# A change to a kernel

A Trainium2 kernel in raw Bass. Each change is traced through the code before it is run; then its result is given, and at the end why.

## The inputs

The reference program's inputs, by name, type and shape:

~~~text
L0_attn_x: float32 [32, 256, 128]
L0_attn_w_qkv: float32 [384, 128]
L0_attn_b_qkv: float32 [384]
L0_attn_w1_write: float32 [64, 128]
L0_attn_w2_write: float32 [64, 128]
L0_attn_w1_read: float32 [64, 128]
L0_attn_w2_read: float32 [64, 128]
L0_attn_w_out: float32 [128, 128]
L0_attn_b_out: float32 [128]
L0_attn_decay_logits: float32 [16]
L0_attn_bias_scale: float32 [16]
L0_ffn_Wg: float32 [128, 8]
L0_ffn_W1: float32 [8, 128, 256]
L0_ffn_W2: float32 [8, 128, 256]
L0_ffn_W3: float32 [8, 256, 128]
L0_c: float32 [32, 128]
L0_wmod: float32 [128, 768]
~~~

## The kernel

This version passes the check below. Parts that the changes do not touch are left out, as marked.

~~~python
import concourse.bass as bass
from concourse import mybir
from contextlib import ExitStack
fp32 = mybir.dt.float32
f32r = mybir.dt.float32r
bf16 = mybir.dt.bfloat16
i32 = mybir.dt.int32
u32 = mybir.dt.uint32
ALU = mybir.AluOpType
ACT = mybir.ActivationFunctionType
AX = mybir.AxisListType
P = 128
NB, T, D = 32, 256, 128
H, DH, PD = 16, 8, 4
NT = T // P
E, HF = 8, 256
NS, NR = 6, 6
# ... lines 18 to 25 left out
DIMS = NS * DH
LINES = NS * NR
PEAK0 = DIMS + LINES
TOP = PEAK0 + 3
MR = P // 2
INC = MR + LINES
LW = T + P
# ... lines 33 to 37 left out
        self.sem, self.per = sem, per
def wait(eng, signal, batch, k=None):
# ... lines 40 to 44 left out
JOBS = [
# ... lines 46 to 48 left out
    (3, 0, "attnT", -1, 1), (3, 1, "kq", 3, 0),
# ... lines 50 to 59 left out
def span(start, count):
    return slice(start, start + count) if isinstance(start, int) else bass.ds(start, count)
def one(batch):
    return span(batch, 1)
def live(batch):
    return not isinstance(batch, int) or 0 <= batch < NB
FILL = {(-3, 0, 1): [("norm", 0)], (-3, 1, 0): [("lines", 0)], (-3, 3, 1): [("kq", 0), ("v", 0)], (-3, 4, 1): [("norm", 1)],
        (-3, 7, 2): [("lineT", 0)],
        (-2, 0, 1): [("lines", 1)], (-2, 3, 1): [("kq", 1), ("v", 1)], (-2, 4, 1): [("norm", 2)], (-2, 7, 2): [("lineT", 1)],
        (-1, 0, 1): [("lines", 2)], (-1, 3, 1): [("kq", 2)], (-1, 4, 1): [("norm", 3)], (-1, 6, 1): [("max0", 0)],
# ... lines 70 to 85 left out
def build(nc, x, w_qkv, b_qkv, w1_write, w2_write, w1_read, w2_read, w_out, b_out,
          decay_logits, bias_scale, Wg, W1, W2, W3, c, wmod, out):
    with ExitStack() as whole:
# ... lines 89 to 109 left out
        QF = [queries[:, n] for n in range(2)]
# ... lines 111 to 117 left out
        dim_rows = [nc.dram_tensor(f"dim_rows{n}", (2, DIMS, H, T), bf16).ap() for n in range(3)]
        line_rows = [nc.dram_tensor(f"line_rows{n}", (2, LINES, H, LW), bf16).ap() for n in range(3)]
# ... lines 120 to 141 left out
        KT = [a(f"KT{n}", [P, H, T], bf16) for n in range(2)]
        KI = a("KI", [P, H, T], bf16)
        QI = a("QI", [P, H, T], bf16)
        VP = [a(f"VP{n}", [P, NT, H, 32]) for n in range(2)]
# ... lines 146 to 152 left out
def setup(nc, stack, sem, sb, v):
    x, mod, ident = v["x"], v["mod"], v["ident"]
    w_proj, decay = v["w_proj"], v["decay"]
    with stack:
# ... lines 157 to 190 left out
        with nc.Block() as block:
            @block.sync
            def _(sp):
                sp.dma_start(wq_raw[:], v["w_qkv"].rearrange("(m p) d -> p m d", p=P)).then_inc(ld_w, 16)
                for n, w in enumerate(("w1_write", "w1_read", "w2_write", "w2_read")):
                    sp.dma_start(wl_raw[:, n, :], v[w]).then_inc(ld_w, 16)
                for half in range(2):
                    for u in range(2):
                        c0 = half * 64 + u * 32
                        sp.dma_start(wo_raw[:, c0:c0 + 32].rearrange("o (j m) -> o j m", j=2),
                                     v["w_out"][:, half * 64:half * 64 + 64].rearrange("o (j u m) -> o u j m", u=2, j=2)[:, u])\
                          .then_inc(ld_w, 16)
                for n in range(8):
                    k = NB * NT // 8
                    sp.dma_start(v["x_all"][:, n * k * D:(n + 1) * k * D].rearrange("p (n d) -> p n d", d=D), xd[:, n * k:(n + 1) * k, :]).then_inc(ld_x, 16)
                sp.wait_ge(ld_x, 128)
            @block.gpsimd
            def _(pool):
# ... lines 209 to 257 left out
                for m in range(2):
                    step(nc.gpsimd.memset(v["KT"][m][64:96].rearrange("p h t -> p (h t)").bitcast(u32), ones_pair))
                    step(nc.gpsimd.memset(pairs(v["KT"][m])[0:PEAK0, :, P // 2:P], 0))
# ... lines 261 to 315 left out
            def _(dve):
# ... lines 317 to 321 left out
                for m in range(2):
                    nc.vector.memset(pairs(v["QF"][m])[0:PEAK0, :, 0:P // 2], 0)
# ... lines 324 to 375 left out
def attend(nc, whole, stack, sb, sem, signal, v):
    x_all, mod, ident = v["x_all"], v["mod"], v["ident"]
    run, onesb, trib, xg = v["run"], v["onesb"], v["trib"], v["xg"]
    dim_rows, line_rows = v["dim_rows"], v["line_rows"]
# ... lines 380 to 382 left out
    with stack.enter_context(ExitStack()):
        a = lambda name, shape, dt=fp32: sb(stack, name, shape, dt)
        KT, QF, KI, QI, VP = v["KT"], v["QF"], v["KI"], v["QI"], v["VP"]
# ... lines 386 to 412 left out
        PT = [a(f"PT{n}", [P, 6 * P]) for n in range(4)]
# ... lines 414 to 454 left out
        rows_loaded = [signal(f"rows_loaded{n}", 64) for n in range(2)]
        lines_loaded = [signal(f"lines_loaded{n}", 32) for n in range(2)]
        pre_ready, maxed = signal("pre_ready", 8), signal("maxed", 8)
# ... lines 458 to 461 left out
        sc_ready, exped, pv_ready = (signal(n, 8) for n in ("sc_ready", "exped", "pv_ready"))
# ... lines 463 to 480 left out
            .rearrange("p k (t x) -> p k t x", t=NT)[:, :, :, 0:2 * triple]
        def diagonal(bank_pair, n):
            return bank_pair[:, n, :].rearrange("p (t k) -> p t k", t=2)[:, :, 0:P]
        def seeded(p):
            return sc[:, 1024 * (p % 2):1024 * (p % 2) + 512].rearrange("p (n t k) -> p n t k", n=2, t=NT)
        def across(p):
            return sc[:, 512 + 256 * (p % 2):768 + 256 * (p % 2)].rearrange("p (n k) -> p n k", n=2)
        def from_first(weights, p, n):
            blocks = weights[:].rearrange("p (g k) -> p g k", g=6)
            return blocks[:, 2 * n:5 + n:4 - n, :] if p % 2 == 0 else blocks[:, n:3 + 2 * n:2 + n, :]
        def from_second(weights, p, n):
            blocks = weights[:].rearrange("p (g k) -> p g k", g=6)
            return blocks[:, 2 * n + 1, :] if p % 2 == 0 else blocks[:, 3 + 2 * n, :]
        def outer_products(eng, ops, jb):
            wait(eng, used["lines"], jb)
            wait(eng, crossed, jb - 1)
            settle(eng, outer_settled)
            for n in range(2):
                p1 = lines[:, n].rearrange("p t (i h) -> p t i h", h=H)
                p2 = lines[:, 2 + n].rearrange("p t (j h) -> p t j h", h=H)
                for t in range(NT):
                    last = ops.tensor_tensor(
                        outer[:, NT * n + t].rearrange("p (i j) h -> p i j h", i=PD),
                        p1[:, t].unsqueeze(2).broadcast_to([P, PD, PD, H]), p2[:, t].unsqueeze(1).broadcast_to([P, PD, PD, H]),
                        ALU.mult)
            last.then_inc(outered.sem, 1)
        def crosses(eng, ops, jb):
            wait(eng, outered, jb)
            wait(eng, squares, jb - 1)
            wait(eng, line_turn, jb - 1)
            by_kind = outer[:].rearrange("p (k t) f h -> p k t f h", k=2)
            ops.tensor_tensor(cross_first, by_kind[:, :, :, 1:4, :], by_kind[:, :, :, 4:13:4, :], ALU.subtract)
            for r, (f0, f1) in enumerate(((11, 14), (13, 7), (6, 9))):
                last = ops.tensor_tensor(cross_last[:, :, :, r, :], by_kind[:, :, :, f0, :], by_kind[:, :, :, f1, :], ALU.subtract)
            last.then_inc(crossed.sem, 1)
        def line_values(eng, ops, jb):
            wait(eng, root_squared, jb)
            a0, a1 = newton
            ops.tensor_tensor(a1[:], a0[:], norm_half[:], ALU.mult).then_inc(newton_step.sem, 1)
            wait(eng, newton_step, jb, 1)
            ops.tensor_tensor(a0[:], a1[:], three_halves[:].unsqueeze(2).broadcast_to([P, KT2, H]), ALU.add)\
              .then_inc(newton_step.sem, 1)
            wait(eng, newton_step, jb, 2)
            ops.tensor_tensor(a1[:], a0[:], root[:], ALU.mult).then_inc(newton_step.sem, 1)
            wait(eng, newton_step, jb, 3)
            ops.tensor_tensor(a0[:], a1[:], v["line_scale"][:], ALU.mult).then_inc(newton_step.sem, 1)
            wait(eng, newton_step, jb, 4)
            wait(eng, ready["lineT"], jb - 1)
            ops.tensor_tensor(line_tok[:].rearrange("p (k t) r h -> p k t r h", k=2),
                                    cross_all.rearrange("p k t (r h) -> p k t r h", h=H),
                                    a0[:].rearrange("p (k t) h -> p k t h", k=2).unsqueeze(3).broadcast_to([P, 2, NT, 6, H]), ALU.mult)\
              .then_inc(line_turn.sem, 1)
        def pad(eng, kind, group):
            _, rows = nc.values_load_multi_w_load_instructions(
                pad_at[0:1, group[0]:group[-1] + 1], engines=[kind], min_val=0, max_val=E * CAP - P,
                skip_runtime_bounds_check_because="the rows are worked out from counts on the chip and bounded there")
            for e, row in zip(group, rows):
                eng.dma_start(xg[span(row, P), :], pads[:, e, :]).then_inc(padded, 16)
        with nc.Block() as block:
            @block.sync
            def _(sp):
                def hold(signal, batch, k=None):
                    wait(sp, signal, batch, k)
                    settle(sp, sp_settled)
                def slots(rows):
                    return rows.rearrange("(s r) h t -> (r h) s t", s=NS)
                def spread(dst, parts, kq, done):
                    for s0, count, part in COMP_K if kq == 0 else COMP_Q:
                        src = parts[:, part:part + 1].broadcast_to([parts.shape[0], count, parts.shape[2]]) if kq == 0 else parts[:, 0:count]
                        sp.dma_start(dst[:, s0:s0 + count], src).then_inc(done, 16)
                def store_dims(jb):
                    for half in range(2):
                        hold(rows_loaded[half], jb - 3)
                    hold(dim_low, jb)
                    for kq in range(2):
                        spread(slots(dim_rows[jb % 3][kq]), dim_part[:, :, kq], kq, dims_stored.sem)
                def store_lines(jb):
                    for half in range(2):
                        hold(rows_loaded[half], jb - 3)
                        hold(lines_loaded[half], jb - 3)
# ... lines 561 to 576 stand in the diff
                    heads, done = slice(8 * half, 8 * half + 8), lines_loaded[half].sem
                    for kq, tile in ((0, KI), (1, QI)):
                        sp.dma_start(tile[MR:INC, heads, :], line_rows[jb % 3][kq, :, heads, 0:T]).then_inc(done, 16)
                def load_peaks(jb, par, half):
# ... lines 581 to 598 stand in the diff
                for n, w in enumerate(("W1", "W2")):
                    sp.dma_start(w_raw[:, :, n, :], v[w].rearrange("e p h -> p e h")).then_inc(v["w_loaded"], 16)
                sp.dma_start(v["w3"][:], v["W3"].rearrange("e (m p) d -> p e m d", p=P)).then_inc(v["w_loaded"], 16)
                sp.wait_ge(v["mod_stored"], 16)
                sp.wait_ge(init, 1)
                iterations(sp, body)
                sp.dma_start(xg[E * CAP:XROWS, :].rearrange("(n p) d -> p n d", p=P), pads[:, 8:16, :]).then_inc(padded, 16)
                sp.wait_ge(pads_known, 1)
                pad(sp, mybir.EngineType.SP, range(0, 4))
                sp.wait_ge(padded, 16 * (E + 1))
            @block.tensor
            def _(pe):
                def incidences(b, p):
                    if p % 4 == 0:
                        wait(pe, lines_loaded[p // 4], b)
                    wait(pe, exped, b, p - 1)
                    for n in range(2):
                        h = 2 * p + n
                        for t in range(NT):
                            blk = slice(t * P, (t + 1) * P)
                            last = nc.tensor.matmul(seeded(p)[:, n, t, :], KI[0:INC, h, blk], QI[0:INC, h, blk],
                                                    start=n == 0 and t == 0, stop=True, skip_group_check=True)
                    last.then_inc(inc_ready.sem, 1)
                def scores(b, par, p):
                    wait(pe, weighed, b, p + 1)
                    wait(pe, exped, b, p)
                    if p % 4 == 0:
                        wait(pe, peak_loaded[p // 4], b)
                    for n in range(2):
                        h = 2 * p + n
                        first, second = slice(0, P), slice(P, T)
                        nc.tensor.matmul(seeded(p)[:, n, 0, :], KT[par][0:TOP, h, first], QF[par][0:TOP, h, first], start=False, stop=True,
                                         skip_group_check=True)
                        nc.tensor.matmul(across(p)[:, n, :], KT[par][0:TOP, h, first], QF[par][0:TOP, h, second], start=True, stop=True)
                        last = nc.tensor.matmul(seeded(p)[:, n, 1, :], KT[par][0:TOP, h, second], QF[par][0:TOP, h, second],
                                                start=False, stop=True, skip_group_check=True)
                    last.then_inc(sc_ready.sem, 1)
                def prescores(b, par, p):
                    if p % 4 == 0:
                        wait(pe, rows_loaded[p // 4], b)
                    wait(pe, maxed, b, p)
                    for n in range(2):
                        h = 2 * p + n
                        nc.tensor.matmul(pre[:, n, 0:P], QF[par][0:DIMS + LINES, h, 0:P], KT[par][0:DIMS + LINES, h, 0:P], start=True, stop=False)
                        nc.tensor.matmul(pre[:, n, P:3 * P], QF[par][0:DIMS + LINES, h, P:T], KT[par][0:DIMS + LINES, h, :], start=False, stop=False)
                        last = nc.tensor.matmul(diagonal(pre, n), identb[:], causal[:].unsqueeze(1).broadcast_to([P, 2, P]),
                                                start=False, stop=True)
                    last.then_inc(pre_ready.sem, 1)
                def values_out(b, par, p):
                    if p == 0:
                        wait(pe, used["v"], b)
                    if p % 4 == 0:
                        wait(pe, head_out, b, p // 4)
                    wait(pe, exped, b, p + 3)
                    quad = p % 2
                    heads = [(32 * k, 2 * (p + 2 * (k // 2)) + k % 2, k % 2, PT[(p + 2 * (k // 2)) % 4]) for k in range(4)]
                    for row, h, n, weights in heads:
                        nc.tensor.matmul(pv[row:row + 32, quad, :].rearrange("p (g q) -> p g q", g=2), VP[par][:, 0, h, :],
                                         from_first(weights, p, n), start=True, stop=False)
                    for row, h, n, weights in heads:
                        last = nc.tensor.matmul(pv[row:row + 32, quad, P:T] if quad == 0 else pv[row:row + 32, quad, 0:P],
                                                VP[par][:, 1, h, :], from_second(weights, p, n), start=False, stop=True)
                    last.then_inc(pv_ready.sem, 2)
                def job(name, jb):
                    par = jb % 2
                    if (was := before(name, jb)) is not None:
                        wait(pe, used[was[0]], was[1])
                    B = bank[BANK[name]]
                    if name == "norm":
                        wait(pe, normed, jb)
                        for t in range(NT):
                            last = nc.tensor.transpose(B[:, t * P:(t + 1) * P], xhat[:, t, :], ident[:])
                    elif name == "kq":
                        wait(pe, used["norm"], jb)
                        for n in range(2):
                            last = nc.tensor.matmul(B[:, n * T:(n + 1) * T], w_proj[:, n * D:(n + 1) * D], hT[par][:, 1:T + 1],
                                                    start=True, stop=True)
                    elif name == "lines":
                        wait(pe, used["norm"], jb)
                        for t in range(NT):
# ... lines 679 to 713 left out
                    elif name == "res":
                        wait(pe, used["out"], jb)
                        for t in range(NT):
                            blk = slice(t * P, (t + 1) * P)
# ... lines 718 to 773 left out
            def _(dve):
                def body(b, par):
                    for p in range(8):
# ... lines 777 to 789 left out
                        if live(pb):
                            half, i = pp // 4, 2 * (pp % 4)
                            wait(dve, pre_ready, pb, pp + 1)
# ... lines 793 to 956 left out
            def _(act):
                def evacuate(name, jb, par):
                    B = bank[BANK[name]]
                    wait(act, ready[name], jb)
                    done = used[name].sem
                    if name == "norm":
                        wait(act, ready["v"], jb - 2)
                        nc.scalar.activation(hT[par][:, 1:T + 1], B[:, 0:T], ACT.Identity, bias=mod[:, 0, one(jb)],
                                             scale=mod[:, 1, one(jb)]).then_inc(done, 1)
                    elif name == "kq":
# ... lines 967 to 970 left out
                        last.then_inc(done, 1)
                    elif name == "lineT":
                        wait(act, line_low, jb - 1)
                        nc.scalar.activation(line_val[:].rearrange("p (n k) -> p n k", n=2)[:, :, 0:T],
                                             B[0:6 * H, :].rearrange("p (n k) -> p n k", n=2), ACT.Copy).then_inc(done, 1)
                    elif name == "lines":
                        wait(act, outered, jb - 1)
                        nc.scalar.activation(lines[:], B[:, :].rearrange("p (t s i) -> p s t i", t=NT, s=4), ACT.Copy).then_inc(done, 1)
                    elif name == "v":
                        wait(act, pv_ready, jb - 2)
                        nc.scalar.activation(VP[par][:, :, :, 0:DH], B[:, 0:T].rearrange("p (t h d) -> p t h d", t=NT, d=DH),
                                             ACT.Copy).then_inc(done, 1)
                    elif name[:-1] == "max":
                        half = int(name[-1])
                        wait(act, peak_loaded[half], jb - 1)
                        nc.scalar.activation(peakT[half][:], B[0:24, 0:T], ACT.Copy, scale=-1.0).then_inc(done, 1)
                    elif name == "attnT":
                        nc.scalar.activation(attnT[:], B[:, 0:T], ACT.Copy).then_inc(done, 1)
                    elif name == "out":
                        wait(act, ready["res"], jb - 1)
                        nc.scalar.activation(yT[:], B[:, 0:T], ACT.Identity, bias=v["gate_bias"][:, one(jb)],
                                             scale=mod[:, 2, one(jb)]).then_inc(done, 1)
                    elif name == "norm2":
                        wait(act, ready["back"], jb - 1)
                        nc.scalar.activation(h2T[:], B[:, 0:T], ACT.Identity, bias=mod[:, 3, one(jb)],
                                             scale=mod[:, 4, one(jb)]).then_inc(done, 1)
                    elif name == "back":
                        wait(act, scattered, jb - 2)
                        nc.scalar.activation(stage[par][:, :, :, 0:D], B[:, 0:T].rearrange("p (t d) -> p t d", t=NT).unsqueeze(2)
                                             .broadcast_to([P, NT, 2, D]), ACT.Copy).then_inc(done, 1)
# ... lines 1001 to 1005 left out
                def exponentials(b, p):
                    wait(act, sc_ready, b, p + 1)
                    wait(act, pv_ready, b, (-2, 0, 0, 0, 2, 4, 4, 4)[p])
                    window = slice(6 * P * (p % 2), 6 * P * (p % 2) + 6 * P)
# ... lines 1010 to 1015 left out
                def body(b, par):
                    for p in range(8):
# ... lines 1018 to 1046 left out
                        if p == 3 and live(b + 3):
                            wait(act, used["kq"], b + 3)
# ... lines 1049 to 1075 left out
                def weights_first(e):
                    if e == 0:
                        act.wait_ge(v["w_loaded"], 16 * 3)
                        wait(act, sc_ready, NB - 1)
                        wait(act, pre_ready, NB - 1)
                    nc.scalar.activation(w_hi[:, e, :], w_lo[:, e, :].bitcast(fp32), ACT.Copy).then_inc(w_high, 1)
                def normalise(jb, rs, nb, xhat, read, done):
# ... lines 1083 to 1087 left out
                    last.then_inc(done.sem, 1)
# ... lines 1089 to 1094 left out
            def _(pool):
# ... lines 1096 to 1150 left out
                def inverse_std(jb, var, mv, ve, nm, stepped, rs, done, nb, shift, last_read):
# ... lines 1152 to 1157 left out
                    nc.gpsimd.tensor_tensor(rs[:], ve[:], v["neg_half"][:], ALU.pow).then_inc(done.sem, 1)
                    wait(pool, done, jb)
# ... lines 1160 to 1204 left out
def experts(nc, whole, sb, sem, signal, v):
# ... lines 1206 to 1209 left out
    with whole.enter_context(ExitStack()) as stack:
# ... lines 1211 to 1250 left out
        def quarter(c):
            return c // 4, slice(4 * (c % 4), 4 * (c % 4) + 4)
        def eighth(o):
            return slice(o % 2 * QN // 2, (o % 2 + 1) * QN // 2)
# ... lines 1255 to 1258 left out
        with nc.Block() as block:
            @block.sync
            def _(sp):
                def body(i, count):
                    for r in range(count):
                        row, = known(mybir.EngineType.SP, row_i, one(tile_at(i, r)), XROWS - P)
                        if not (isinstance(i, int) and i == 0):
                            wait(sp, y_sent[r % 8], i - 1, 16 * (r // 8 + 1))
                        sp.dma_start(xt[r][:], xg[span(row, P), :]).then_inc(x_loaded[r].sem, 16)
                tiles(sp, body)
                for n in range(8):
                    sp.wait_ge(y_sent[n].sem, 16 * (TILES // 8))
                for o in range(8):
                    sp.dma_start(ya[o // 2][:, eighth(o)], yab_rows[0, :, o * QN // 2:(o + 1) * QN // 2]).then_inc(y_loaded[o], 16)
                for c in range(16):
                    q, n = quarter(c)
                    wait(sp, summed_odd if c % 2 else summed, c // 2)
                    sp.dma_start(outd[:, 2 * c:2 * c + 2], ya[q][:, n].rearrange("p (b t) d -> p b t d", t=NT)).then_inc(stored, 16)
                sp.wait_ge(stored, 16 * 16)
# ... lines 1278 to 1444 left out
~~~

## The check

Each version is built for the chip and then run in the instruction-level simulator with its race detector on. The run must end, and the outputs must be finite and agree with the reference within bounds. A version can fail by a data race, a semaphore race, a deadlock, NaN or inf, wrong values, a read of memory that it has not written, or a refusal by the build. The simulator fills memory that was never written with NaN and refuses most reads of bytes that still belong to an earlier tile. The race detector takes semaphore waits and drains, with what follows from them, as order. Queue order serves between TensorE's matmuls and transposes, except in the row-tile case below; on another engine it does not order a compute instruction's write after an earlier compute instruction's read, whatever the distance. It also counts as data races, when nothing orders them, two engines on one PSUM bank and 32-partition quadrant, reads included; two matmuls from different row tiles of one tiling mode into one bank and quadrant; and two Pool instructions in which different Q7 cores both read or both write the same 16 partitions, the cores being counted from each operand's start partition. A wait on an engine's compute instruction covers its earlier compute instructions. Most reads of SBUF or PSUM bytes last written under another tensor's name are refused, padding included.

## Change 1, to the kernel above

~~~diff
--- before.py
+++ after.py
@@ -561,16 +561,20 @@
                     hold(line_low, jb)
                     for kq in range(2):
                         spread(slots(line_rows[jb % 3][kq]), line_part[:, :, kq * LW:(kq + 1) * LW], kq, lines_stored.sem)
-                def load_rows(jb, par, half):
+                def load_dims(jb, par, half):
                     hold(dims_stored, jb)
+                    hold(sc_ready, jb - 2, 4 * half + 4)
+                    hold(pre_ready, jb - 1, 4 * half + 1)
+                    heads = slice(8 * half, 8 * half + 8)
+                    for kq, tile in ((0, KT[par]), (1, QF[par])):
+                        sp.dma_start(tile[0:DIMS, heads, :], dim_rows[jb % 3][kq, :, heads, :]).then_inc(rows_loaded[half].sem, 16)
+                def load_decayed(jb, par, half):
                     hold(lines_stored, jb)
                     hold(sc_ready, jb - 2, 4 * half + 4)
-                    hold(pre_ready, jb - 1, 4 * half + 1)
-                    heads, done = slice(8 * half, 8 * half + 8), rows_loaded[half].sem
+                    heads = slice(8 * half, 8 * half + 8)
                     for kq, tile in ((0, KT[par]), (1, QF[par])):
-                        sp.dma_start(tile[0:DIMS, heads, :], dim_rows[jb % 3][kq, :, heads, :]).then_inc(done, 16)
-                        sp.dma_start(tile[DIMS:DIMS + LINES, heads, kq * P:kq * P + P],
-                                     line_rows[jb % 3][kq, :, heads, T:LW]).then_inc(done, 16)
+                        sp.dma_start(tile[DIMS:PEAK0, heads, kq * P:kq * P + P], line_rows[jb % 3][kq, :, heads, T:LW])\
+                          .then_inc(rows_loaded[half].sem, 16)
                 def load_lines(jb, half):
                     hold(lines_stored, jb)
                     hold(inc_ready, jb - 1, 4 * half + 4)
@@ -581,18 +585,22 @@
                     hold(used[f"max{half}"], jb)
                     sp.dma_start(QF[par][PEAK0:TOP, 8 * half:8 * half + 8, :], peakT[half][:]).then_inc(peak_loaded[half].sem, 16)
                 def body(b, par):
+                    if live(b + 1):
+                        load_dims(b + 1, 1 - par, 1)
+                        load_decayed(b + 1, 1 - par, 1)
                     if live(b):
                         load_peaks(b, par, 1)
                     if live(b + 1):
-                        load_rows(b + 1, 1 - par, 1)
                         load_lines(b + 1, 0)
                     if live(b + 2):
                         store_lines(b + 2)
+                        load_dims(b + 2, par, 0)
                     if live(b + 1):
                         load_peaks(b + 1, 1 - par, 0)
+                    if live(b + 2):
+                        load_decayed(b + 2, par, 0)
+                    if live(b + 1):
                         load_lines(b + 1, 1)
-                    if live(b + 2):
-                        load_rows(b + 2, par, 0)
                     if live(b + 3):
                         store_dims(b + 3)
                 w_raw = v["w_lo"][:].bitcast(fp32).rearrange("p e (n h) -> p e n h", n=2)
~~~

### Trace

1. The diff, hunk by hunk.
   - Hunk 1 splits `load_rows` in two. `load_dims` writes `KT[par]`/`QF[par]` rows 0:48 from `dim_rows[jb % 3]`. `load_decayed` writes rows 48:84, 128 columns, from `line_rows[jb % 3]`. Both increment `rows_loaded[half]`. `load_dims` holds `dims_stored`, `sc_ready`, `pre_ready`; `load_decayed` holds `lines_stored`, `sc_ready`, without `pre_ready`.
   - Hunk 2 reorders the SP body: half 1 of batch b+1 moves ahead of `load_peaks(b, par, 1)`. `load_dims(b + 2, par, 0)` moves ahead of `load_peaks(b + 1, 1 - par, 0)`. `load_decayed(b + 2, par, 0)` moves ahead of `load_lines(b + 1, 1)`.

2. Constants. `DIMS` = 6·8 = 48, `LINES` = 36, `PEAK0` = 84, `TOP` = 87. `DIMS:PEAK0` equals the removed `DIMS:DIMS + LINES`. Columns are `kq * P:kq * P + P`: KT takes 0:128, QF takes 128:256. The source `T:LW` is 256:384, also 128 wide. Each DMA keeps its shape and stays between DRAM and SBUF, on the SP queue, with no cast. Legality closes on those slices.

3. Semaphore count. Per half and batch, `load_dims` issues two DMAs of 16 and `load_decayed` two of 16, giving 64. `signal(f"rows_loaded{n}", 64)` matches. Could PE pass with only the dims landed? `wait(pe, rows_loaded[p // 4], b)` carries no k and asks for the whole batch's 64; the dims give 32. The Trainium skill, on DMA semaphores, warns that two DMAs sharing a semaphore may fill each other's count; that matters only if batch jb+1's increments can mix with batch jb's.

4. Can they mix, given that `load_decayed` lacks `pre_ready`? `load_dims(jb, ., half)` holds `pre_ready, jb - 1, 4 * half + 1`. That comes from `prescores(jb-1, 4*half)`, whose PE wait on the full `rows_loaded[half]` of jb-1 precedes its matmuls. `load_decayed` of the same jb and half always comes later in the SP program, so the sequencer has already passed that wait. Half 0: `load_dims(b + 2, par, 0)`, then peaks, then `load_decayed(b + 2, par, 0)`. Half 1: adjacent. No mixing.

5. SBUF write after read. Batch b+2, half 0 uses `par`, last read by `scores(b, 0..3)` and `prescores(b, 0..3)`. `hold(sc_ready, jb - 2, 4 * half + 4)` is sc_ready(b) at 4, covering scores 0 to 3, heads 0 to 7. Prescores of b precede prescore (b+1, 0) if PE emits them in batch order; pre_ready(b+1) at 1 then covers them. Since `pre_ready` is one counter with 8 per batch, its value 8(b+1)+1 also implies all eight of batch b. Half 1 of b+1: sc_ready(b-1) at 8 covers all its scores, and pre_ready(b) at 5 includes all eight prescores of b-1. Both writes are ordered.

6. Read after write from DRAM. `load_dims(b + 2)` reads what `store_dims(b + 2)` wrote in iteration b-1; `hold(dims_stored, jb)` demands completion. `load_decayed(b + 2, par, 0)` needs `store_lines(b + 2)`, which stands earlier in the same iteration, and holds `lines_stored`. `load_dims(b + 1, ., 1)` and `load_decayed(b + 1, ., 1)` read batches stored in iterations b-2 and b-1. No load stands before its own store.

7. DRAM reuse. `store_dims(b + 3)` rewrites slot b % 3 after `rows_loaded[half]` of b, both halves. Half 0 of b was issued in iteration b-2 and half 1 in b-1, each including the decayed part. `store_lines(b + 2)` rewrites slot (b-1) % 3 after rows_loaded and lines_loaded of b-1. All were issued by iteration b-1. By step 4 those thresholds belong to exactly the batch named.

8. Deadlock at the new head of the body. `load_dims(b + 1, ., 1)` waits for sc_ready(b-1, 8) and pre_ready(b, 5), and `load_peaks(b, par, 1)` is now behind it. Does either need peaks (b, 1)? Peaks (b, 1) serve `scores(b, 4)`, through `if p % 4 == 0: wait(pe, peak_loaded[p // 4], b)`. `scores(b-1, 7)` needs peaks, incidences and exponentials of b-1. `prescores(b, 4)` needs rows_loaded[1] of b, issued in iteration b-1, and `maxed` for earlier pairs. Meanwhile `load_peaks(b, ., 1)` itself holds max1 of b, a later product than prescore 4. No cycle shows there.

9. Deadlock in the middle. `load_dims(b + 2, par, 0)` waits for sc_ready(b, 4) and pre_ready(b+1, 1). Now behind it are peaks (b+1, 0) and lines (b+1, 1). `scores(b, 3)` uses peaks (b, 0) from iteration b-1 and lines (b, 0). `prescores(b+1, 0)` uses rows (b+1, 0) from iteration b-1. `FILL` has `(-1, 6, 1): ... ("max0", 0)`, so max0 of b+1 comes at p = 6 of iteration b, and prescores (b+1, 0..3) precede it. `load_lines(b + 1, 0)`, which incidences of b+1 may need early, stays ahead of this wait. The full PE body is left out, so its exact interleaving is not visible, but the visible dependences point only backwards.

10. First trips. b = -3: only `store_dims(0)`. b = -2: `store_lines(0)`, dims (0, 0), decayed (0, 0), `store_dims(1)`; negative-batch waits existed before for the same arguments. b = -1: dims and decayed (0, 1), lines (0, 0), `store_lines(1)`, dims (1, 0) holding pre_ready(0, 1). That prescore needs rows (0, 0), loaded in b = -2. Then peaks (0, 0), decayed (1, 0), lines (0, 1). Middle, b = 10: dims/decayed (11, 1) into tile 1; dims/decayed (12, 0) into tile 0. Last: b = 29 loads (31, 0), b = 30 loads (31, 1), b = 31 only peaks (31, 1). Every half is loaded once.

11. Orders that other loads borrowed from `load_rows`. `load_peaks(b + 1, ., 0)` writes QF rows 84:87 and needs scores (b-1, 0..3) finished; dims (b+1, 0) in iteration b-1 waited for that. Peaks (b, 1) inherit sc_ready(b-2, 8) from dims (b, 1) in iteration b-1. Where `live(b + 2)` (half 0) or `live(b + 1)` (half 1) holds, a peak load now follows an additional, later score hold: sc_ready(b, 4) for half 0, sc_ready(b-1, 8) for half 1, so the PE waits on `peak_loaded` of the previous batch are passed.

12. Store semaphores: `store_lines(b + 2)` increments after SP fully waited `lines_stored` of b+1 in decayed (b+1, 0), iteration b-1. `store_dims(b + 3)` follows dims (b+2, 0), which waited `dims_stored` of b+2. `settle(sp, sp_settled)` is called one more time per half; its body is left out, so any fixed count behind it cannot be checked.

13. Weighing. The riskiest new access is `load_decayed(b + 2, par, 0)` without its own `pre_ready`; the earlier `hold(pre_ready, jb - 1, 4 * half + 1)` in `load_dims` on the same sequencer closes it. The remaining doubts are the unseen PE interleaving and `settle`. The printed lines forecast a pass.

Verdict before the run: it passes the check (chance of passing: 89 in 100).

### Result

The version passed the check. It also gave the right result on a Trainium2 chip.

## Why change 1 passed

A near version failed with a semaphore race:

~~~text
SemaphoreRace: SP (I-385) increments semaphore 172:rows_loaded0 from 64 to 80 and is not ordered after PE (I-2617)'s wait for it >= 64, which can be met by SP (I-343) (incremented it to 48), SP (I-344) (incremented it to 64) and also by SP (I-344) (incremented it to 64) and this update: on hardware the wait may pass after either.
~~~

From that version to this one:

~~~diff
--- before.py
+++ after.py
@@ -565,4 +565,5 @@
                     hold(dims_stored, jb)
                     hold(sc_ready, jb - 2, 4 * half + 4)
+                    hold(pre_ready, jb - 1, 4 * half + 1)
                     heads = slice(8 * half, 8 * half + 8)
                     for kq, tile in ((0, KT[par]), (1, QF[par])):
~~~

The split leaves four DMA increments of 16 on `rows_loaded[half]`: two from `load_dims`, two from `load_decayed`. PE's `wait(pe, rows_loaded[p // 4], b)` asks for all 64. The weakest place is the first increment for the next batch, now made by `load_dims`. `hold(pre_ready, jb - 1, 4 * half + 1)` keeps it right: that value follows `prescores(jb - 1, 4 * half)`, which PE starts only after that wait. `load_decayed` needs no copy, because SP issues it after `load_dims` of the same batch and half.

The near version lacked that line in `load_dims`. The message shows `rows_loaded0` going from 64 to 80 at SP (I-385), unordered after PE (I-2617)'s wait for 64. I-385 is likely the first DMA of `load_dims` for batch 1, half 0. There `hold(sc_ready, jb - 2, ...)` names batch -1 and cannot cover batch 0's PE wait.

The rule comes from the message: an increment must be ordered after an earlier wait that it could meet, or after the increments which that wait counted. The Trainium skill's DMA page gives the physical reason: engines finish independently, so a later DMA's early completions can fill an earlier DMA's count. The hold also orders the overwrite of `KT`/`QF` after earlier prescore reads. The version gave the right result on the chip; the near version on a chip: not run.

The trace in hindsight. The forecast was right. Step 4 decided it: the `pre_ready` hold in `load_dims` puts PE's wait for the previous batch before any new increment, and SP program order carries this to `load_decayed`. Step 3 had posed the right question with the right count, 32 from the dims against 64. Step 5 covers the overwrite by the same hold. Steps 5, 8 and 9 assumed the order of the PE body, which is left out, and step 12 left the body of `settle` open. The pass settles both doubts for this build: no deadlock, and the extra `settle` call per half does no harm.

To carry over. When one group of DMAs on a shared semaphore is split and its first part moves earlier, check that this first part itself waits, or comes on its sequencer after a wait, for proof that the consumer passed its wait for the previous batch, or that the increments which that wait counted have all arrived; a later part on the same sequencer then inherits that order.
